# A change to a kernel

A Trainium2 kernel in raw Bass. Each change is traced through the code before it is run; then its result is given, and at the end why.

## The inputs

From the reference program:

~~~python
kernel_name = 'mk_vit_tower_postln_d1_tok_img256_r4_887709'
~~~

The reference program's inputs, by name, type and shape:

~~~text
x: float32 [4, 64, 128, 64]
L0_tok_W: float32 [64, 1152]
L0_attn_Wq: float32 [64, 64]
L0_attn_bq: float32 [64]
L0_attn_Wk: float32 [64, 64]
L0_attn_bk: float32 [64]
L0_attn_Wv: float32 [64, 64]
L0_attn_bv: float32 [64]
L0_ffn_Wq_pk: float32 [64, 512]
L0_ffn_pk_keys: float32 [2, 64, 8, 32]
L0_ffn_Wq: float32 [64, 512]
L0_ffn_keys_table: float32 [32768, 64]
L0_ffn_values_table: float32 [32768, 64]
L0_ffn_Wo: float32 [512, 64]
~~~

## The kernel

This version passes the check below. Lines that stand in the diff are not repeated here, as marked.

~~~python
# ... lines 1 to 7 stand in the diff
B, C, T, V = 4, 64, 128, 64
PATCH, STRIDE = 16, 8
N = T // STRIDE
S = V * N
P = 128
TPB = S // P
TILES = B * TPB
VT = P // N
D = 64
FREQS = PATCH // 2 + 1
H, NK, TOPK, DK = 8, 64, 16, 32
NKV = NK * NK
KV = 2 * D
SCALE = D ** -0.5
# ... lines 22 to 33 stand in the diff
            return ctx.enter_context(nc.sbuf_tensor(name, shape, dt))
        def ps(name, shape):
            return ctx.enter_context(nc.psum_tensor(name, shape, F32))
        def sem(name):
# ... lines 38 to 44 stand in the diff
        wqkv = sb("wqkv", [D + 1, 3, D])
        wpk = sb("wpk", [DK, 2 * H, D])
        keysT = sb("keysT", [DK, 2 * H, NK])
        msim = sb("msim", [D, 2 * H * NK])
        wffq = sb("wffq", [D, H * D])
        wo = sb("wo", [P, 4, D])
        k1T = sb("k1T", [D, S])
        v1 = sb("v1", [P, TPB, D])
        kT = sb("kT", [D, H, S])
        vs = sb("vs", [P, TPB, H, D])
        xin = sb("xin", [P, T * VT])
        hT = sb("hT", [D + 1, P])
        hn = sb("hn", [P, D])
        q1T = sb("q1T", [D, P])
        mask1 = sb("mask1", [P, S])
        mask2 = sb("mask2", [P, S])
        sm = sb("sm", [P, S])
        prob = sb("prob", [P, S])
        pT = sb("pT", [P, S])
        col = sb("col", [P, 16])
        y1 = sb("y1", [P, D])
        x1 = sb("x1", [P, D])
        x1c = sb("x1c", [P, D])
        x1T = sb("x1T", [D, P])
        sims = sb("sims", [P, 2, H, NK])
        rest = sb("rest", [P, 2, GROUP, NK])
        rs = sb("rs", [P, 2, GROUP, TOPK])
        ri = sb("ri", [P, 2, GROUP, TOPK], U32)
        code1 = sb("code1", [P, GROUP, TOPK])
        cs = sb("cs", [P, GROUP, CAND])
        cs2 = sb("cs2", [P, GROUP, CAND])
        cc = sb("cc", [P, GROUP, CAND])
        fs = sb("fs", [P, GROUP, TOPK])
# ... lines 78 to 96 stand in the diff
        psT = ps("psT", [P, S])
        psA = ps("psA", [P, 512])
        psK = ps("psK", [P, 512])
        psO = ps("psO", [P, H * D])
        psF = ps("psF", [P, 512])
        c_loaded = sem("c_loaded")
        zeroed = sem("zeroed")
        wtok_zeroed = sem("wtok_zeroed")
        prep_pe = sem("prep_pe")
        prep_act = sem("prep_act")
        x_loaded = sem("x_loaded")
        tok_done = sem("tok_done")
        hT_ready = sem("hT_ready")
        proj_done = sem("proj_done")
        qkv_ready = sem("qkv_ready")
        mask1_ready = sem("mask1_ready")
        mask2_ready = sem("mask2_ready")
        s1_done = sem("s1_done")
        s1_masked = sem("s1_masked")
        p1_ready = sem("p1_ready")
        p1T_done = sem("p1T_done")
        p1T_ready = sem("p1T_ready")
        pv1_done = sem("pv1_done")
        x1_ready = sem("x1_ready")
        x1T_done = sem("x1T_done")
        x1T_ready = sem("x1T_ready")
        sims_done = sem("sims_done")
        sims_ready = sem("sims_ready")
        fd_ready = sem("fd_ready")
        fe_ready = sem("fe_ready")
        routed = sem("routed")
# ... lines 128 to 134 stand in the diff
        qT_ready = sem("qT_ready")
        s2_done = sem("s2_done")
        s2_masked = sem("s2_masked")
        p2_ready = sem("p2_ready")
        p2T_done = sem("p2T_done")
        p2T_ready = sem("p2T_ready")
        pv2_done = sem("pv2_done")
        o_ready = sem("o_ready")
        oT_done = sem("oT_done")
        oT_ready = sem("oT_ready")
# ... lines 145 to 153 stand in the diff
            (ident[:], ident_d), (mask[:], mask_d), (iota[:].rearrange("p c k -> p (c k)"), iota_d),
            (hbase[:].rearrange("p h k -> p (h k)"), hbase_d), (dftm[:], dft),
            (wqkv[:], w_qkv), (wpk[:], w_pk), (keysT[:], keys), (wffq[:], w_q),
            (wo[:], w_o.rearrange("(c p) o -> p c o", p=P)),
        ]
        w_rows = w_tok.rearrange("o (r c) -> r o c", c=C)
        n_rows = 2 * FREQS
        block = ctx.enter_context(nc.Block())
        def tile_in_batch(t):
            return t % TPB
        def own(engine):
            engine.sem_inc(own_waits, 1)
        @block.sync
        def _(sp):
            def load_x(t):
                src = x[bass.ds(t, 1)].rearrange("o c s v -> (o c) s v")
                view = xin[:].rearrange("p (s v) -> p s v", v=VT)
                sp.dma_start(view[0:C], src).then_inc(x_loaded, 16)
                sp.dma_start(view[C:P, 0:T - STRIDE], src[:, STRIDE:T]).then_inc(x_loaded, 16)
# ... lines 173 to 178 stand in the diff
            for dst, src in consts:
                sp.dma_start(dst, src).then_inc(c_loaded, 16)
            sp.wait_ge(tok_done, 1)
            load_x(1)
            def store(t):
                sp.wait_ge(y_ready, t + 1)
# ... lines 185 to 196 stand in the diff
        def _(pool):
            nc.gpsimd.memset(vs[:], 0.0)
            nc.gpsimd.memset(kT[:], 0.0).then_inc(zeroed, 1)
            def gathers(t, first):
                for h in range(H):
                    if h % GROUP == 0:
                        pool.wait_ge(routed, 2 * t + h // GROUP + 1)
                    if not (first and h < SLOTS):
                        pool.wait_ge(combined, H * t + h - SLOTS + 1)
                    own(pool)
                    for k in range(TOPK):
                        pool.indirect_dma_start(
                            G[:, h % SLOTS, k, :], None, table,
                            bass.IndirectOffsetOnAxis(idx[:, h, k:k + 1], 0),
                        ).then_inc(gathered[h % SLOTS], 16)
            gathers(0, True)
            with pool.Fori(1, TILES) as t:
                gathers(t, False)
        @block.tensor
        def _(pe):
            def scores_T(done):
                for j in range(TPB):
                    last = pe.transpose(psT[:, j * P:(j + 1) * P], prob[:, j * P:(j + 1) * P], ident[:])
                last.then_inc(done, 1)
            pe.wait_ge(c_loaded, 16 * (2 + len(consts)))
            for o in range(D):
                pe.matmul(psS[:, o * STRIDE:(o + 1) * STRIDE], wtok[:, o, :], dftm[:], start=True, stop=True)
            for i in range(2 * H):
# ... lines 225 to 231 stand in the diff
                    last = pe.matmul(psA[0:D, 0:P], weff[:, s, :], xv[:, s], start=(s == 0), stop=(s == STRIDE - 1))
                last.then_inc(tok_done, 1)
                pe.wait_ge(hT_ready, t + 1)
                pe.matmul(psA[0:D, 128:256], wqkv[:, 0, :], hT[:], start=True, stop=True)
# ... lines 236 to 241 stand in the diff
                                     start=True, stop=True)
                last.then_inc(s1_done, 1)
                pe.wait_ge(p1_ready, t + 1)
                scores_T(p1T_done)
                pe.wait_ge(p1T_ready, t + 1)
                for j in range(TPB):
# ... lines 248 to 292 stand in the diff
                    last = pe.transpose(psT[:, c * P:(c + 1) * P], on[:, c * P:(c + 1) * P], ident[:])
                last.then_inc(oT_done, 1)
                pe.wait_ge(oT_ready, t + 1)
# ... lines 296 to 313 stand in the diff
            nc.scalar.copy(weff[:].rearrange("p s o -> p o s"), psS[:, 0:512].rearrange("p (o s) -> p o s", s=STRIDE))
            nc.scalar.copy(msim[:], psT[0:D, :])
            act.wait_ge(zeroed, 4)
            nc.scalar.copy(hn[:], ident[:, 0:D]).then_inc(prep_act, 1)
# ... lines 318 to 324 stand in the diff
                nc.scalar.copy(hT[0:D, :], psA[0:D, 0:P]).then_inc(hT_ready, 1)
                act.wait_ge(proj_done, t + 1)
                nc.scalar.mul(q1T[:], psA[0:D, 128:256], SCALE)
# ... lines 328 to 378 stand in the diff
                    ins.then_inc(s, 1)
# ... lines 380 to 391 stand in the diff
                link(nc.vector.bn_aggr(c[:, 10:12], c[:, 4:10]))
                v, y0, t = c[:, 13:14], c[:, 12:13], c[:, 14:15]
                link(nc.vector.tensor_scalar(v, c[:, 11:12], EPS, None, ALU.add))
                link(nc.vector.tensor_scalar(y0.bitcast(U32), v.bitcast(U32), -0.5, float(0x5F3759DF), ALU.mult, ALU.add))
                for _ in range(NEWTON):
                    link(nc.vector.scalar_tensor_tensor(out=t, in0=v, scalar=y0, in1=y0, op0=ALU.mult, op1=ALU.mult))
                    link(nc.vector.tensor_scalar(t, t, -0.5, 1.5, ALU.mult, ALU.add))
                    link(nc.vector.tensor_scalar(y0, y0, t, None, ALU.mult))
                return nc.vector.tensor_scalar(dst[:], y[:], c[:, 10:11], c[:, 12:13], ALU.subtract, ALU.mult)
            def masked_max(link, m, c):
                own(dve)
# ... lines 403 to 413 stand in the diff
                link(nc.vector.scalar_tensor_tensor(out=y1[:], in0=psF[:, 0:D], scalar=col[:, 3:4], in1=hn[:],
# ... lines 415 to 423 stand in the diff
                for a, g in rows:
                    last = nc.vector.max(rs[:, a, g, 0:8], sims[:, a, GROUP * r + g, :])
                link(last)
                own(dve)
                for a, g in rows:
                    nc.vector.max_index(ri[:, a, g, 0:8], rs[:, a, g, 0:8], sims[:, a, GROUP * r + g, :])
                for a, g in rows:
                    last = nc.vector.match_replace(rest[:, a, g, :], rs[:, a, g, 0:8], sims[:, a, GROUP * r + g, :], LOW)
                link(last)
                own(dve)
                for a, g in rows:
                    last = nc.vector.max(rs[:, a, g, 8:16], rest[:, a, g, :])
                link(last)
                own(dve)
# ... lines 438 to 447 stand in the diff
                        shape = [P, GROUP, nr, n_c]
                        ins = nc.vector.tensor_tensor(
                            dst[:, :, at:at + nr * n_c].rearrange("p g (r c) -> p g r c", c=n_c),
                            row[:, :, r0:r0 + nr, None].broadcast_to(shape),
# ... lines 452 to 459 stand in the diff
                link(last)
                own(dve)
                for g in range(GROUP):
                    nc.vector.max_index(pos[:, g, 0:8], fs[:, g, 0:8], cs[:, g, :])
                for g in range(GROUP):
                    last = nc.vector.match_replace(cs2[:, g, :], fs[:, g, 0:8], cs[:, g, :], LOW)
                link(last)
                own(dve)
                for g in range(GROUP):
                    last = nc.vector.max(fs[:, g, 8:16], cs2[:, g, :])
                link(last)
                nc.vector.tensor_tensor(fd[:], fs[:], fs[:, :, 0:1].broadcast_to([P, GROUP, TOPK]),
                                        ALU.subtract).then_inc(fd_ready, 1)
# ... lines 473 to 534 stand in the diff
    rows = []
    for half in range(2):
        angle = 2 * np.pi * f * (np.arange(STRIDE)[None, :] + STRIDE * half) / PATCH
        rows += [np.cos(angle) / np.sqrt(PATCH), -np.sin(angle) / np.sqrt(PATCH)]
# ... lines 539 to 550 stand in the diff
    dft, ident, strip, iota, hbase = shape_constants()
    a = np.ascontiguousarray
    qkv = np.stack([np.concatenate([np.asarray(w), np.asarray(b)[None, :]], 0) for w, b in
                    ((L0_attn_Wq, L0_attn_bq), (L0_attn_Wk, L0_attn_bk), (L0_attn_Wv, L0_attn_bv))], 1)
    arrays = {
        "x": a(np.asarray(x).reshape(B, C, T, TPB, VT).transpose(0, 3, 1, 2, 4).reshape(TILES, C, T, VT)),
        "w_tok": a(L0_tok_W),
        "w_qkv": a(qkv),
        "w_pk": a(np.asarray(L0_ffn_Wq_pk).reshape(D, 2 * H, DK).transpose(2, 1, 0)),
        "keys": a(np.asarray(L0_ffn_pk_keys).transpose(3, 0, 2, 1).reshape(DK, 2 * H, NK)),
# ... lines 561 to 567 stand in the diff
           for n, v in arrays.items()}
    out = nc.dram_tensor("out", (TILES, P, D), F32, kind="ExternalOutput").ap()
    build(nc, out=out, **aps)
    r = run_bass_kernel_spmd(nc, [arrays], core_ids=[0])
    return r.results[0]["out"].reshape(B, S, D)
~~~

## The check

Each version is built for the chip and then run in the instruction-level simulator with its race detector on. The run must end, and the outputs must be finite and agree with the reference within bounds. A version can fail by a data race, a semaphore race, a deadlock, NaN or inf, wrong values, a read of memory that it has not written, or a refusal by the build. The simulator fills memory that was never written with NaN and refuses most reads of bytes that still belong to an earlier tile. The race detector takes semaphore waits and drains, with what follows from them, as order. Queue order serves between TensorE's matmuls and transposes, except in the row-tile case below; on another engine it does not order a compute instruction's write after an earlier compute instruction's read, whatever the distance. It also counts as data races, when nothing orders them, two engines on one PSUM bank and 32-partition quadrant, reads included; two matmuls from different row tiles of one tiling mode into one bank and quadrant; and two Pool instructions in which different Q7 cores both read or both write the same 16 partitions, the cores being counted from each operand's start partition. A wait on an engine's compute instruction covers its earlier compute instructions. Most reads of SBUF or PSUM bytes last written under another tensor's name are refused, padding included.

## Change 1, to the kernel above

~~~diff
--- before.py
+++ after.py
@@ -1,7 +1,7 @@
 from contextlib import ExitStack
 import concourse.bass as bass
 from concourse import mybir
-F32, BF16, U32 = mybir.dt.float32, mybir.dt.bfloat16, mybir.dt.uint32
+F32, F16, U32 = mybir.dt.float32, mybir.dt.float16, mybir.dt.uint32
 ALU = mybir.AluOpType
 ACT = mybir.ActivationFunctionType
 AX_X = mybir.AxisListType.X
@@ -22,12 +22,16 @@
 EPS = 1e-5
 NEWTON = 3
 NORM_STEPS = 4 + 3 * NEWTON
+FRONT_STEPS = 3 + NORM_STEPS
+ROUTE_STEPS = 17
 NEG = -1e30
 LOW = -3e38
 SLOTS = 4
 GROUP = 4
 BLOCKS = [(0, 1, 16), (1, 1, 8), (2, 2, 5), (4, 4, 3), (8, 8, 1)]
 CAND = sum(nr * nc_ for _, nr, nc_ in BLOCKS)
+PLACES = -(-CAND // 8) * 8
+MID = NKV // 2
 def build(nc, x, w_tok, w_qkv, w_pk, keys, w_q, table, w_o, dft, ident_d, mask_d, iota_d, hbase_d, out):
     with ExitStack() as ctx:
         def sb(name, shape, dt=F32):
@@ -38,7 +42,7 @@
             return ctx.enter_context(nc.semaphore(name))
         ident = sb("ident", [P, P])
         mask = sb("mask", [P, S - P + S])
-        iota = sb("iota", [P, CAND, TOPK], BF16)
+        iota = sb("iota", [P, PLACES, TOPK], F16)
         hbase = sb("hbase", [P, H, TOPK])
         dftm = sb("dftm", [4 * FREQS, STRIDE])
         weff = sb("weff", [P, STRIDE, D])
@@ -78,19 +82,21 @@
         fd = sb("fd", [P, GROUP, TOPK])
         fe = sb("fe", [P, GROUP, TOPK])
         pos = sb("pos", [P, GROUP, TOPK], U32)
-        posb = sb("posb", [P, GROUP, TOPK], BF16)
-        eq = sb("eq", [P, GROUP, CAND, TOPK], BF16)
-        pick = sb("pick", [P, GROUP, CAND, TOPK])
+        posh = sb("posh", [P, GROUP, TOPK], F16)
+        eq = sb("eq", [P, GROUP, PLACES, TOPK], F16)
+        ccm = sb("ccm", [P, GROUP, PLACES, TOPK], F16)
+        picked = sb("picked", [P, GROUP, TOPK])
         fsum = sb("fsum", [P, 2, GROUP])
         idx = sb("idx", [P, H, TOPK], U32)
         wgt = sb("wgt", [P, H, TOPK])
         G = sb("G", [P, SLOTS, TOPK, KV])
         wtok = G[0:4 * FREQS].rearrange("p s k (h c) -> p (s k) (h c)", c=C)
-        kn = sb("kn", [P, D])
+        kvn = sb("kvn", [P, KV])
         qT = sb("qT", [D, H, P])
         on = sb("on", [P, H * D])
         oT = sb("oT", [P, 4, P])
-        col2 = sb("col2", [P, 16])
+        col2 = [sb(f"col2_{i}", [P, 4]) for i in range(2)]
+        colb = sb("colb", [P, 16])
         y2 = sb("y2", [P, D])
         yo = sb("yo", [P, D])
         psS = ps("psS", [P, S])
@@ -128,7 +134,8 @@
         gathered = [sem(f"gathered{i}") for i in range(SLOTS)]
         weighted = sem("weighted")
         combined = sem("combined")
-        kv_copied = sem("kv_copied")
+        kv_summed = sem("kv_summed")
+        v_ready = sem("v_ready")
         kT_done = sem("kT_done")
         kT_ready = sem("kT_ready")
         qT_done = sem("qT_done")
@@ -145,9 +152,13 @@
         wo_done = sem("wo_done")
         y_ready = sem("y_ready")
         stored = sem("stored")
+        yo_free = sem("yo_free")
+        cc_ready = sem("cc_ready")
+        ccm_ready = sem("ccm_ready")
         front_step = sem("front_step")
         route_step = sem("route_step")
         mix_step = sem("mix_step")
+        scores_step = sem("scores_step")
         own_waits = sem("own_waits")
         back_step = sem("back_step")
         consts = [
@@ -173,6 +184,7 @@
                 sp.dma_start(view[C:P, T - STRIDE:T],
                              src[:, T - 1:T].broadcast_to([C, STRIDE, VT])).then_inc(x_loaded, 16)
             load_x(0)
+            sp.sem_inc(yo_free, 1)
             sp.wait_ge(wtok_zeroed, 1)
             sp.dma_start(wtok[0:n_rows, :, 0:C], w_rows).then_inc(c_loaded, 16)
             sp.dma_start(wtok[n_rows:2 * n_rows, :, C:P], w_rows).then_inc(c_loaded, 16)
@@ -185,12 +197,12 @@
                 own(sp)
                 sp.dma_start(out[bass.ds(t, 1)].rearrange("o p d -> (o p) d"), yo[:]).then_inc(stored, 16)
                 sp.wait_ge(stored, 16 * t + 16)
-                own(sp)
+                sp.sem_inc(yo_free, 1)
             with sp.Fori(0, TILES - 2) as t:
-                store(t)
                 sp.wait_ge(tok_done, t + 2)
                 own(sp)
                 load_x(t + 2)
+                store(t)
             store(TILES - 2)
             store(TILES - 1)
         @block.gpsimd
@@ -225,7 +237,7 @@
                 last = pe.matmul(psT[0:D, i * NK:(i + 1) * NK], wpk[:, i, :], keysT[:, i, :], start=True, stop=True)
             last.then_inc(prep_pe, 1)
             pe.wait_ge(prep_act, 1)
-            def front(t):
+            def front_tokens(t):
                 pe.wait_ge(x_loaded, 48 * t + 48)
                 xv = xin[:].rearrange("p (n s v) -> p s v n", s=STRIDE, v=VT)
                 for s in range(STRIDE):
@@ -236,6 +248,7 @@
                 pe.matmul(psA[0:D, 256:384], wqkv[:, 1, :], hT[:], start=True, stop=True)
                 pe.matmul(psA[:, 384:448], hT[:], wqkv[:, 2, :], start=True, stop=True)
                 pe.transpose(psA[:, 448:512], hT[0:D, :], ident[0:D, 0:D]).then_inc(proj_done, 1)
+            def front_attention(t):
                 pe.wait_ge(qkv_ready, t + 1)
                 for j in range(2):
                     last = pe.matmul(psS[:, j * 512:(j + 1) * 512], q1T[:], k1T[:, j * 512:(j + 1) * 512],
@@ -248,45 +261,54 @@
                     last = pe.matmul(psF[:, 0:D], pT[:, j * P:(j + 1) * P], v1[:, j, :],
                                      start=(j == 0), stop=(j == TPB - 1))
                 last.then_inc(pv1_done, 1)
+            def front_scores(t):
                 pe.wait_ge(x1_ready, t + 1)
                 own(pe)
-                pe.transpose(psK[0:D, 256:384], x1[:], ident[:]).then_inc(x1T_done, 1)
+                pe.transpose(psF[0:D, 256:384], x1[:], ident[:]).then_inc(x1T_done, 1)
                 pe.wait_ge(x1T_ready, t + 1)
                 for j in range(2):
                     last = pe.matmul(psS[:, j * 512:(j + 1) * 512], x1T[:], msim[:, j * 512:(j + 1) * 512],
                                      start=True, stop=True)
                 last.then_inc(sims_done, 1)
+                pe.wait_ge(sims_ready, t + 1)
             def queries(t):
                 for h in range(H):
                     last = pe.matmul(psT[0:D, h * P:(h + 1) * P], wffq[:, h * D:(h + 1) * D], x1T[:],
                                      start=True, stop=True)
                 last.then_inc(qT_done, 1)
-            def mix(t, h, last_tile):
-                n = H * t + h + 1
-                pe.wait_ge(weighted, n)
-                for k in range(TOPK):
-                    last = pe.matmul(psK[:, 0:KV], ident[:], G[:, h % SLOTS, k, :],
-                                     start=(k == 0), stop=(k == TOPK - 1))
-                last.then_inc(combined, 1)
-                pe.wait_ge(kv_copied, n)
-                own(pe)
-                pe.transpose(psK[0:D, 128:256], kn[:], ident[:]).then_inc(kT_done, 1)
-                pe.wait_ge(kT_ready, n)
-                if h == 0:
-                    pe.wait_ge(qT_ready, t + 1)
-                    if not last_tile:
-                        pe.wait_ge(sims_ready, t + 2)
-                for j in range(2):
-                    last = pe.matmul(psS[:, j * 512:(j + 1) * 512], qT[:, h, :], kT[:, h, j * 512:(j + 1) * 512],
-                                     start=True, stop=True)
-                last.then_inc(s2_done, 1)
-                pe.wait_ge(p2_ready, n)
-                scores_T(p2T_done)
-                pe.wait_ge(p2T_ready, n)
-                for j in range(TPB):
-                    last = pe.matmul(psO[:, h * D:(h + 1) * D], pT[:, j * P:(j + 1) * P], vs[:, j, h, :],
-                                     start=(j == 0), stop=(j == TPB - 1))
-                last.then_inc(pv2_done, 1)
+                pe.wait_ge(qT_ready, t + 1)
+            def slot(new, old):
+                if old:
+                    t, h = old
+                    pe.wait_ge(kT_ready, H * t + h + 1)
+                    for j in range(2):
+                        last = pe.matmul(psS[:, j * 512:(j + 1) * 512], qT[:, h, :], kT[:, h, j * 512:(j + 1) * 512],
+                                         start=True, stop=True)
+                    last.then_inc(s2_done, 1)
+                if new:
+                    t, h = new
+                    pe.wait_ge(weighted, H * t + h + 1)
+                    rows = G[:, h % SLOTS].rearrange("p k d -> p (k d)")
+                    for k in range(4):
+                        last = pe.matmul(psK[:], ident[:], rows[:, k * 512:(k + 1) * 512], start=(k == 0), stop=(k == 3))
+                    last.then_inc(combined, 1)
+                if old:
+                    t, h = old
+                    pe.wait_ge(p2_ready, H * t + h + 1)
+                    scores_T(p2T_done)
+                if new:
+                    t, h = new
+                    pe.wait_ge(kv_summed, H * t + h + 1)
+                    own(pe)
+                    pe.transpose(psF[0:D, 128:256], kvn[:, 0:D], ident[:]).then_inc(kT_done, 1)
+                if old:
+                    t, h = old
+                    pe.wait_ge(p2T_ready, H * t + h + 1)
+                    pe.wait_ge(v_ready, H * t + h + 1)
+                    for j in range(TPB):
+                        last = pe.matmul(psO[:, h * D:(h + 1) * D], pT[:, j * P:(j + 1) * P], vs[:, j, h, :],
+                                         start=(j == 0), stop=(j == TPB - 1))
+                    last.then_inc(pv2_done, 1)
             def back(t):
                 pe.wait_ge(o_ready, H * t + H)
                 for c in range(4):
@@ -296,18 +318,29 @@
                 for c in range(4):
                     last = pe.matmul(psF[:, D:2 * D], oT[:, c, :], wo[:, c, :], start=(c == 0), stop=(c == 3))
                 last.then_inc(wo_done, 1)
-            def tile(t, last_tile):
-                queries(t)
-                if not last_tile:
-                    pe.wait_ge(qT_ready, t + 1)
-                    front(t + 1)
+            def tile(t, first_tile=False, last_tile=False):
                 for h in range(H):
-                    mix(t, h, last_tile)
-                back(t)
-            front(0)
-            with pe.Fori(0, TILES - 1) as t:
-                tile(t, False)
-            tile(TILES - 1, True)
+                    slot((t, h), (t, h - 1) if h else None if first_tile else (t - 1, H - 1))
+                    if h == 0:
+                        queries(t)
+                    if h == 1 and not first_tile:
+                        back(t - 1)
+                    if not last_tile:
+                        if h == 1:
+                            front_tokens(t + 1)
+                        if h == 2:
+                            front_attention(t + 1)
+                        if h == 3:
+                            front_scores(t + 1)
+            front_tokens(0)
+            front_attention(0)
+            front_scores(0)
+            tile(0, first_tile=True)
+            with pe.Fori(1, TILES - 1) as t:
+                tile(t)
+            tile(TILES - 1, last_tile=True)
+            slot(None, (TILES - 1, H - 1))
+            back(TILES - 1)
         @block.scalar
         def _(act):
             act.wait_ge(prep_pe, 1)
@@ -318,7 +351,7 @@
             def mask_for(t, dst, ready):
                 at = (TPB - 1) * P - tile_in_batch(t) * P
                 nc.scalar.copy(dst[:], mask[:, bass.ds(at, S)]).then_inc(ready, 1)
-            def front(t):
+            def front_tokens(t):
                 j = tile_in_batch(t)
                 mask_for(t, mask1, mask1_ready)
                 act.wait_ge(tok_done, t + 1)
@@ -328,51 +361,78 @@
                 nc.scalar.copy(k1T[:, bass.ds(j * P, P)], psA[0:D, 256:384])
                 nc.scalar.copy(v1[:, bass.ds(j, 1), :].rearrange("p o d -> p (o d)"), psA[:, 384:448])
                 nc.scalar.copy(hn[:], psA[:, 448:512]).then_inc(qkv_ready, 1)
+            def front_attention(t):
                 act.wait_ge(s1_masked, t + 1)
                 nc.scalar.activation(prob[:], sm[:], ACT.Exp, bias=col[:, 1:2], accum_out=col[:, 2:3]).then_inc(p1_ready, 1)
                 act.wait_ge(p1T_done, t + 1)
                 nc.scalar.copy(pT[:], psT[:]).then_inc(p1T_ready, 1)
+            def front_scores(t):
                 act.wait_ge(x1T_done, t + 1)
-                nc.scalar.copy(x1T[:], psK[0:D, 256:384]).then_inc(x1T_ready, 1)
+                nc.scalar.copy(x1T[:], psF[0:D, 256:384]).then_inc(x1T_ready, 1)
                 act.wait_ge(sims_done, t + 1)
                 nc.scalar.copy(sims[:].rearrange("p a h k -> p (a h k)"), psS[:]).then_inc(sims_ready, 1)
             def route(t, r):
+                act.wait_ge(cc_ready, 2 * t + r + 1)
+                nc.scalar.copy(ccm[:, :, 0:CAND, :], cc[:, :, :, None].broadcast_to([P, GROUP, CAND, TOPK])).then_inc(ccm_ready, 1)
                 act.wait_ge(fd_ready, 2 * t + r + 1)
                 nc.scalar.activation(fe[:], fd[:], ACT.Exp).then_inc(fe_ready, 1)
-            def mix(t, h):
-                n = H * t + h + 1
-                j = tile_in_batch(t)
-                act.wait_ge(combined, n)
-                nc.scalar.copy(kn[:], psK[:, 0:D])
-                nc.scalar.copy(vs[:, bass.ds(j, 1), h, :].rearrange("p o d -> p (o d)"), psK[:, D:KV]).then_inc(kv_copied, 1)
-                act.wait_ge(kT_done, n)
-                nc.scalar.copy(kT[:, h, bass.ds(j * P, P)], psK[0:D, 128:256]).then_inc(kT_ready, 1)
-                act.wait_ge(s2_masked, n)
-                nc.scalar.activation(prob[:], sm[:], ACT.Exp, bias=col2[:, 1:2], accum_out=col2[:, 2:3]).then_inc(p2_ready, 1)
-                act.wait_ge(p2T_done, n)
-                nc.scalar.copy(pT[:], psT[:]).then_inc(p2T_ready, 1)
-            def tile(t, last_tile):
+            def queries(t):
                 mask_for(t, mask2, mask2_ready)
                 act.wait_ge(qT_done, t + 1)
                 nc.scalar.mul(qT[:].rearrange("p h q -> p (h q)"), psT[0:D, :], SCALE).then_inc(qT_ready, 1)
-                if not last_tile:
-                    front(t + 1)
-                for h in range(H):
-                    mix(t, h)
-                    if h % GROUP == GROUP - 1 and not last_tile:
-                        route(t + 1, h // GROUP)
+            def slot(new, old):
+                if old:
+                    t, h = old
+                    c = col2[h % 2]
+                    act.wait_ge(s2_masked, H * t + h + 1)
+                    nc.scalar.activation(prob[:], sm[:], ACT.Exp, bias=c[:, 1:2], accum_out=c[:, 2:3]).then_inc(p2_ready, 1)
+                if new:
+                    t, h = new
+                    act.wait_ge(kv_summed, H * t + h + 1)
+                    nc.scalar.copy(vs[:, bass.ds(tile_in_batch(t), 1), h, :].rearrange("p o d -> p (o d)"),
+                                   kvn[:, D:KV]).then_inc(v_ready, 1)
+                if old:
+                    t, h = old
+                    act.wait_ge(p2T_done, H * t + h + 1)
+                    nc.scalar.copy(pT[:], psT[:]).then_inc(p2T_ready, 1)
+                if new:
+                    t, h = new
+                    act.wait_ge(kT_done, H * t + h + 1)
+                    nc.scalar.copy(kT[:, h, bass.ds(tile_in_batch(t) * P, P)], psF[0:D, 128:256]).then_inc(kT_ready, 1)
+            def back(t):
                 act.wait_ge(oT_done, t + 1)
                 nc.scalar.copy(oT[:].rearrange("p c q -> p (c q)"), psT[:, 0:512]).then_inc(oT_ready, 1)
-            front(0)
-            for r in range(2):
-                route(0, r)
-            with act.Fori(0, TILES - 1) as t:
-                tile(t, False)
-            tile(TILES - 1, True)
+            def tile(t, first_tile=False, last_tile=False):
+                for h in range(H):
+                    slot((t, h), (t, h - 1) if h else None if first_tile else (t - 1, H - 1))
+                    if h == 0:
+                        queries(t)
+                    if h == 1 and not first_tile:
+                        back(t - 1)
+                    if not last_tile:
+                        if h == 1:
+                            front_tokens(t + 1)
+                        if h == 2:
+                            front_attention(t + 1)
+                        if h == 3:
+                            front_scores(t + 1)
+                        if h == 4 or h == 6:
+                            route(t + 1, (h - 4) // 2)
+            front_tokens(0)
+            front_attention(0)
+            front_scores(0)
+            route(0, 0)
+            route(0, 1)
+            tile(0, first_tile=True)
+            with act.Fori(1, TILES - 1) as t:
+                tile(t)
+            tile(TILES - 1, last_tile=True)
+            slot(None, (TILES - 1, H - 1))
+            back(TILES - 1)
         @block.vector
         def _(dve):
-            def steps(s, per_call, call):
-                k = [0]
+            def steps(s, per_call, call, first=0, last=None):
+                k = [first]
                 def link(ins):
                     k[0] += 1
                     assert k[0] <= per_call
@@ -380,12 +440,13 @@
                     dve.wait_ge(s, per_call * call + k[0])
                     return ins
                 def closed():
-                    assert k[0] == per_call, k
+                    assert k[0] == (per_call if last is None else last), k
                 return link, closed
             nc.vector.memset(wtok, 0.0).then_inc(wtok_zeroed, 1)
             nc.vector.memset(k1T[:], 0.0).then_inc(zeroed, 1)
             nc.vector.memset(v1[:], 0.0).then_inc(zeroed, 1)
-            nc.vector.memset(hT[D:D + 1, :], 1.0).then_inc(zeroed, 1)
+            nc.vector.memset(hT[D:D + 1, :], 1.0)
+            nc.vector.memset(ccm[:], 0.0).then_inc(zeroed, 1)
             def norm(link, y, c, dst):
                 link(nc.vector.bn_stats(c[:, 4:10], y[:]))
                 own(dve)
@@ -403,11 +464,14 @@
                 link(nc.vector.tensor_tensor_reduce(out=sm[:], in0=psS[:], in1=m[:], scale=1.0, scalar=LOW,
                                                     op0=ALU.add, op1=ALU.max, accum_out=c[:, 0:1]))
                 return nc.vector.tensor_scalar(c[:, 1:2], c[:, 0:1], -1.0, None, ALU.mult)
-            def front(t):
-                link, closed = steps(front_step, 3 + NORM_STEPS, t)
+            def front_attention(t):
+                link, closed = steps(front_step, FRONT_STEPS, t, 0, 1)
                 dve.wait_ge(s1_done, t + 1)
                 dve.wait_ge(mask1_ready, t + 1)
                 masked_max(link, mask1, col).then_inc(s1_masked, 1)
+                closed()
+            def front_scores(t):
+                link, closed = steps(front_step, FRONT_STEPS, t, 1)
                 dve.wait_ge(p1_ready, t + 1)
                 link(nc.vector.reciprocal(col[:, 3:4], col[:, 2:3]))
                 dve.wait_ge(pv1_done, t + 1)
@@ -415,9 +479,9 @@
                                                     op0=ALU.mult, op1=ALU.add))
                 norm(link, y1, col, x1).then_inc(x1_ready, 1)
                 closed()
-            def route(t, r):
-                link, closed = steps(route_step, 13, 2 * t + r)
-                rows = [(a, g) for a in range(2) for g in range(GROUP)]
+            rows = [(a, g) for a in range(2) for g in range(GROUP)]
+            def route_keys(t, r):
+                link, closed = steps(route_step, ROUTE_STEPS, 2 * t + r, 0, 6)
                 if r == 0:
                     dve.wait_ge(sims_ready, t + 1)
                     own(dve)
@@ -438,10 +502,7 @@
                 for a, g in rows:
                     last = nc.vector.max_index(ri[:, a, g, 8:16], rs[:, a, g, 8:16], rest[:, a, g, :])
                 link(last)
-                link(nc.vector.scalar_tensor_tensor(
-                    out=code1[:].rearrange("p g k -> p (g k)"), in0=ri[:, 1].rearrange("p g k -> p (g k)"),
-                    scalar=float(NK), in1=hbase[:, GROUP * r:GROUP * r + GROUP].rearrange("p g k -> p (g k)"),
-                    op0=ALU.mult, op1=ALU.add))
+                link(nc.vector.tensor_scalar(code1[:], ri[:, 1], float(NK), float(-MID), ALU.mult, ALU.add))
                 def pairs(dst, row, column):
                     at = 0
                     for r0, nr, n_c in BLOCKS:
@@ -452,8 +513,11 @@
                             column[:, :, None, 0:n_c].broadcast_to(shape), ALU.add)
                         at += nr * n_c
                     return ins
-                pairs(cs, rs[:, 0], rs[:, 1])
-                link(pairs(cc, ri[:, 0], code1[:]))
+                pairs(cc, ri[:, 0], code1[:]).then_inc(cc_ready, 1)
+                link(pairs(cs, rs[:, 0], rs[:, 1]))
+                closed()
+            def route_pairs(t, r):
+                link, closed = steps(route_step, ROUTE_STEPS, 2 * t + r, 6, 11)
                 own(dve)
                 for g in range(GROUP):
                     last = nc.vector.max(fs[:, g, 0:8], cs[:, g, :])
@@ -473,62 +537,96 @@
                 for g in range(GROUP):
                     last = nc.vector.max_index(pos[:, g, 8:16], fs[:, g, 8:16], cs2[:, g, :])
                 link(last)
-                link(nc.vector.tensor_copy(posb[:], pos[:]))
-                shape = [P, GROUP, CAND, TOPK]
-                nc.vector.tensor_tensor(eq[:], posb[:, :, None, :].broadcast_to(shape),
-                                        iota[:, None, :, :].broadcast_to(shape), ALU.is_equal)
+                link(nc.vector.tensor_copy(posh[:], pos[:]))
+                closed()
+            def route_rows(t, r):
+                link, closed = steps(route_step, ROUTE_STEPS, 2 * t + r, 11)
+                heads = slice(GROUP * r, GROUP * (r + 1))
+                shape = [P, GROUP, PLACES, TOPK]
+                link(nc.vector.tensor_tensor(eq[:], posh[:, :, None, :].broadcast_to(shape),
+                                             iota[:, None, :, :].broadcast_to(shape), ALU.is_equal))
+                dve.wait_ge(ccm_ready, 2 * t + r + 1)
+                link(nc.vector.tensor_tensor(eq[:], eq[:], ccm[:], ALU.mult))
                 dve.wait_ge(fe_ready, 2 * t + r + 1)
-                link(nc.vector.tensor_reduce(fsum[:, 0, :], fe[:], AX_X, ALU.add))
+                nc.vector.tensor_reduce(fsum[:, 0, :], fe[:], AX_X, ALU.add)
+                n = PLACES
+                for _ in range(3):
+                    n //= 2
+                    link(nc.vector.tensor_tensor(eq[:, :, 0:n, :], eq[:, :, 0:n, :], eq[:, :, n:2 * n, :], ALU.add))
                 nc.vector.reciprocal(fsum[:, 1, :], fsum[:, 0, :])
-                link(nc.vector.tensor_tensor(pick[:], eq[:], cc[:, :, :, None].broadcast_to(shape), ALU.mult))
-                nc.vector.tensor_tensor(wgt[:, GROUP * r:GROUP * (r + 1), :], fe[:],
-                                        fsum[:, 1, :, None].broadcast_to([P, GROUP, TOPK]), ALU.mult)
-                with nc.allow_low_precision(reason="whole numbers below 2**15"):
-                    nc.vector.tensor_reduce(idx[:, GROUP * r:GROUP * (r + 1), :],
-                                            pick[:].rearrange("p g c k -> p g k c"), AX_X, ALU.add).then_inc(routed, 1)
+                link(nc.vector.tensor_reduce(picked[:], eq[:, :, 0:n, :].rearrange("p g c k -> p g k c"), AX_X, ALU.add))
+                nc.vector.tensor_tensor(wgt[:, heads, :], fe[:], fsum[:, 1, :, None].broadcast_to([P, GROUP, TOPK]), ALU.mult)
+                nc.vector.tensor_tensor(idx[:, heads, :], picked[:], hbase[:, heads, :], ALU.add).then_inc(routed, 1)
                 closed()
-            def mix(t, h):
-                n = H * t + h + 1
-                link, closed = steps(mix_step, 2, n - 1)
-                dve.wait_ge(gathered[h % SLOTS], 16 * TOPK * (2 * t + h // SLOTS + 1))
-                dve.wait_ge(routed, 2 * t + h // GROUP + 1)
-                g = G[:, h % SLOTS]
-                nc.vector.tensor_tensor(g, g, wgt[:, h, :, None].broadcast_to([P, TOPK, KV]), ALU.mult).then_inc(weighted, 1)
-                dve.wait_ge(s2_done, n)
-                if h == 0:
+            def slot(new, old, older):
+                if new:
+                    t, h = new
+                    dve.wait_ge(routed, 2 * t + h // GROUP + 1)
+                    dve.wait_ge(gathered[h % SLOTS], 16 * TOPK * (2 * t + h // SLOTS + 1))
+                    g = G[:, h % SLOTS]
+                    nc.vector.tensor_tensor(g, g, wgt[:, h, :, None].broadcast_to([P, TOPK, KV]), ALU.mult).then_inc(weighted, 1)
+                if older:
+                    t, h = older
+                    c = col2[h % 2]
+                    link, closed = steps(mix_step, 1, H * t + h)
+                    dve.wait_ge(p2_ready, H * t + h + 1)
+                    link(nc.vector.reciprocal(c[:, 3:4], c[:, 2:3]))
+                    dve.wait_ge(pv2_done, H * t + h + 1)
+                    nc.vector.tensor_scalar(on[:, h * D:(h + 1) * D], psO[:, h * D:(h + 1) * D], c[:, 3:4], None,
+                                            ALU.mult).then_inc(o_ready, 1)
+                    closed()
+                if old:
+                    t, h = old
+                    link, closed = steps(scores_step, 1, H * t + h)
+                    dve.wait_ge(s2_done, H * t + h + 1)
                     dve.wait_ge(mask2_ready, t + 1)
-                masked_max(link, mask2, col2).then_inc(s2_masked, 1)
-                dve.wait_ge(p2_ready, n)
-                link(nc.vector.reciprocal(col2[:, 3:4], col2[:, 2:3]))
-                dve.wait_ge(pv2_done, n)
-                nc.vector.tensor_scalar(on[:, h * D:(h + 1) * D], psO[:, h * D:(h + 1) * D], col2[:, 3:4], None,
-                                        ALU.mult).then_inc(o_ready, 1)
-                closed()
-            def back(t, last_tile):
+                    masked_max(link, mask2, col2[h % 2]).then_inc(s2_masked, 1)
+                    closed()
+                if new:
+                    t, h = new
+                    dve.wait_ge(combined, H * t + h + 1)
+                    nc.vector.tensor_reduce(kvn[:], psK[:].rearrange("p (k d) -> p d k", d=KV), AX_X, ALU.add)\
+                        .then_inc(kv_summed, 1)
+            def back(t):
                 link, closed = steps(back_step, 1 + NORM_STEPS, t)
-                if last_tile:
-                    dve.wait_ge(stored, 16 * t)
                 dve.wait_ge(wo_done, t + 1)
                 link(nc.vector.tensor_tensor(y2[:], psF[:, D:2 * D], x1c[:], ALU.add))
-                norm(link, y2, col2, yo).then_inc(y_ready, 1)
+                dve.wait_ge(yo_free, t + 1)
+                norm(link, y2, colb, yo).then_inc(y_ready, 1)
                 closed()
-            def tile(t, last_tile):
-                dve.wait_ge(x1_ready, t + 1)
-                nc.vector.tensor_copy(x1c[:], x1[:])
-                if not last_tile:
-                    front(t + 1)
+            def tile(t, first_tile=False, last_tile=False):
                 for h in range(H):
-                    mix(t, h)
-                    if h % GROUP == GROUP - 1 and not last_tile:
-                        route(t + 1, h // GROUP)
-                back(t, last_tile)
+                    slot((t, h), (t, h - 1) if h else None if first_tile else (t - 1, H - 1),
+                         (t, h - 2) if h > 1 else None if first_tile else (t - 1, H - 2 + h))
+                    if h == 1 and not first_tile:
+                        back(t - 1)
+                    if h == 1:
+                        dve.wait_ge(x1_ready, t + 1)
+                        nc.vector.tensor_copy(x1c[:], x1[:])
+                    if not last_tile:
+                        if h == 2:
+                            front_attention(t + 1)
+                        if h == 3:
+                            front_scores(t + 1)
+                        if h == 4 or h == 6:
+                            route_keys(t + 1, (h - 4) // 2)
+                            route_pairs(t + 1, (h - 4) // 2)
+                        if h == 5 or h == 7:
+                            route_rows(t + 1, (h - 5) // 2)
             dve.wait_ge(c_loaded, 16 * (2 + len(consts)))
-            front(0)
+            front_attention(0)
+            front_scores(0)
             for r in range(2):
-                route(0, r)
-            with dve.Fori(0, TILES - 1) as t:
-                tile(t, False)
-            tile(TILES - 1, True)
+                route_keys(0, r)
+                route_pairs(0, r)
+                route_rows(0, r)
+            tile(0, first_tile=True)
+            with dve.Fori(1, TILES - 1) as t:
+                tile(t)
+            tile(TILES - 1, last_tile=True)
+            slot(None, (TILES - 1, H - 1), (TILES - 1, H - 2))
+            slot(None, None, (TILES - 1, H - 1))
+            back(TILES - 1)
 def shape_constants():
     import numpy as np
     f = np.arange(FREQS)[:, None]
@@ -539,12 +637,11 @@
     dft = np.concatenate(rows, 0).astype(np.float32)
     ident = np.eye(P, dtype=np.float32)
     strip = np.where(np.arange(2 * S - P)[None, :] <= S - P + np.arange(P)[:, None], 0.0, NEG).astype(np.float32)
-    iota = np.broadcast_to(np.arange(CAND)[None, :, None], (P, CAND, TOPK)).reshape(P, -1)
-    hbase = np.broadcast_to((NKV * np.arange(H))[None, :, None], (P, H, TOPK)).reshape(P, -1).astype(np.float32)
+    iota = np.broadcast_to(np.arange(PLACES)[None, :, None], (P, PLACES, TOPK)).reshape(P, -1).astype(np.float16)
+    hbase = np.broadcast_to((MID + NKV * np.arange(H))[None, :, None], (P, H, TOPK)).reshape(P, -1).astype(np.float32)
     return dft, ident, strip, iota, hbase
 def kernel(x, L0_tok_W, L0_attn_Wq, L0_attn_bq, L0_attn_Wk, L0_attn_bk, L0_attn_Wv, L0_attn_bv,
            L0_ffn_Wq_pk, L0_ffn_pk_keys, L0_ffn_Wq, L0_ffn_keys_table, L0_ffn_values_table, L0_ffn_Wo):
-    import ml_dtypes
     import numpy as np
     import concourse.bacc as bacc
     from concourse.bass_utils import run_bass_kernel_spmd
@@ -561,7 +658,7 @@
         "w_q": a(L0_ffn_Wq),
         "table": a(np.concatenate([np.asarray(L0_ffn_keys_table), np.asarray(L0_ffn_values_table)], 1)),
         "w_o": a(L0_ffn_Wo),
-        "dft": dft, "ident_d": ident, "mask_d": strip, "iota_d": iota.astype(ml_dtypes.bfloat16), "hbase_d": hbase,
+        "dft": dft, "ident_d": ident, "mask_d": strip, "iota_d": iota, "hbase_d": hbase,
     }
     nc = bacc.Bacc("TRN2", target_bir_lowering=False, num_devices=1)
     aps = {n: nc.dram_tensor(n, v.shape, mybir.dt.from_np(v.dtype), kind="ExternalInput").ap()
~~~

### Trace

1. The hunks, in order.
- `BF16` becomes `F16`. CAND stays 16+8+10+12+8 = 54; new constants: `PLACES` = 56, `MID` = 2048, `FRONT_STEPS` = 16, `ROUTE_STEPS` = 17.
- SBUF: `iota`, `posh`, `eq`, `ccm` are fp16; `picked`, `kvn`, `col2[0..1]` and `colb` are new; `pick` and `kn` go.
- New semaphores: `kv_summed`, `v_ready`, `yo_free`, `cc_ready`, `ccm_ready`, `scores_step`.
- SP: `yo_free` increments; `store(t)` moves after `load_x(t + 2)`.
- PE, ACT, DVE: `front` is split, `mix` becomes the pipelined `slot`, and the x1 and key transposes move from psK to psF.
- DVE: `route` is split in three, the index selection runs in fp16, and `kvn` is reduced from psK.
- Host: `iota` spans `PLACES`, `hbase` gains `MID`.

2. Link counts. Front: 1 link in `masked_max`; then reciprocal, y1 and 13 in `norm` give 16. `route_keys`: four links over `last`, code1 and `pairs(cs...)` give 6. `route_pairs`: max, match_replace, max, max_index, posh give 11. `route_rows`: eq, mult, three halvings and picked give 17. All asserts hold.

3. Numbers. `code1` = ri1·64 − 2048 spans −2048 to 1984, and `cc` spans −2048 to 2047, exact in fp16. Columns 54 and 55 of `ccm` come from `memset(ccm[:], 0.0)`. The halvings run 56, 28, 14, 7 with one nonzero per column. `idx` = picked + 2048 + 4096·h equals the old index. `zeroed` still totals 4 (kT, k1T, v1, ccm). The last increment also covers the `hT` row memset. `tensor_reduce` into `picked` and `kvn` writes fp32.

4. Space. `pick` (4·54·16·4 = 13,824 B) goes and `ccm` (7,168 B) arrives, so SBUF shrinks. No PSUM tensor is added.

5. Key/value sum. Four 512-column matmuls into psK, one bank, sum rows k, k+4, k+8, k+12; the reduce over `p d k` adds the remaining four. Can the next group overwrite psK early? It waits on `weighted` n+1, which DVE issues after `kv_summed` n, and a wait covers earlier instructions of that engine. Does the `kvn` write pass the readers of head h−1? It waits on `combined` h. PE issues that after the h−1 transpose and after waiting on `kT_ready` h−1, which ACT raises after its `vs` copy of h−1. Both readers are covered.

6. psF is one bank with four users: columns 0:64 (pv1), 64:128 (wo), 128:256 (key transpose), 256:384 (x1 transpose). The Trainium skill, "PSUM — Partial Sum Buffer", states that two engines on one bank and quadrant collide even at disjoint columns and even read against read. Each pair is tested.
- ACT kT copy of head h−1 against the PE transpose of head h: `pe.wait_ge(kT_ready, ...)` opens the slot.
- `back(t-1)` at h = 1: the wo matmuls wait on `oT_ready`, raised after the ACT kT copy of head 1. The DVE read of `psF[:, D:2 * D]` waits on `wo_done`. The next transpose, head 2, waits on `kv_summed`, which DVE raises after its `back`.
- h = 2: pv1 waits on `p1T_ready`, raised by ACT after the kT copy of head 2. Ordered.

7. Slot h = 3 is the remaining case. The DVE order in `tile` is `front_attention(t + 1)` after slot 2, then slot 3, then `front_scores(t + 1)`. That function holds `dve.wait_ge(pv1_done, t + 1)` and then `scalar_tensor_tensor(out=y1[:], in0=psF[:, 0:D], ...)`. For tile 0 this is `front_scores(1)`:
- The last DVE instruction of slot (0,3) raises `kv_summed` to 4.
- PE passes `pe.wait_ge(kv_summed, H * t + h + 1)` at 4 and issues `pe.transpose(psF[0:D, 128:256], kvn[:, 0:D], ident[:])`, which writes quadrants 0 and 1 of psF.
- DVE meanwhile waits on `p1_ready` ≥ 2 and `pv1_done` ≥ 2, both met during h = 2. It links the reciprocal and reads `psF[:, 0:D]` on all 128 partitions.
Is the read ordered against that write? DVE's latest PE waits are `s2_done` and `combined` = 4. PE raises both before the transpose in `slot`. `kT_done` is awaited only by ACT. In the other direction, PE's wait at 4 covers DVE instructions up to the reduce, and the y1 read comes after it. The first PE wait that covers the read is `x1_ready`, after the slot. The second line of that DVE call is left out, but it only carries `op0`, `op1`; the following line is printed. Nothing orders the two accesses.
The ACT copy `psF[0:D, 128:256]` after `kT_done` = 4 is likewise unordered against the same DVE read. In the old code these transposes used psK, which DVE did not read. The same pair recurs in tile 15 (`kv_summed` 124) and tile 30 (244); tile 31 has no front.

8. Is anything met earlier? Prologue: `front_scores(0)` has no key transposes near it. The x1 transpose waits on `x1_ready`, after the DVE read of psF.
- psT: `queries(0)` follows the prologue's `sims_ready` wait, which covers the ACT `pT` copy, and ends with `qT_ready`. In later tiles it follows pv2's `p2T_ready` wait.
- psS: s1 of tile 1 follows slot 2, where `p2_ready` implies `s2_masked`. s2 in slot 3 follows `p1_ready`.
- `pT`: ACT's p1 copy waits on `p1T_done`, issued after pv2 of the slot. `prob` is rewritten after ACT waited on the preceding transpose.
- `sm`: DVE's s1 write waits on `s1_done`, which follows PE's `p2_ready` wait.
- psO: head h−2 is read into `on` in slot h after `pv2_done`. The next pv2, head h−1, waits on `p2T_ready`, which descends from `s2_masked` h−1, raised after that read.
These close.

9. Deadlock check on tile 0. DVE slot 1 waits on `s2_done` 1, which needs `kT_ready` 1 and `queries(0)`; both come from slot 0. `routed` for tile 1, group 0 is raised at h = 5, and those gathers also need `combined` 5 to 8, reached by slot 7. SP starts `yo_free` at 1, so `back(0)` passes; `store(0)` follows `tok_done` 2, raised at h = 1 of tile 0. `load_x(t+2)` now waits only on `tok_done` t+2, and `store(t)` blocks SP until `y_ready` t+1 in tile t+1 at h = 1, ahead of PE's need for the following load. No cycle appears before step 7's point.

10. Weighing. The build constraints, counts and arithmetic hold, and no hang precedes tile 0, slot 3. There the DVE read of `psF[:, 0:D]` has no semaphore order against the PE write and the ACT read of `psF[0:D, 128:256]`, in one bank and quadrants 0 and 1. The missing order is present on every schedule and in 31 tiles. A refusal of the fp16 elementwise operations by the builder is not shown by any printed line. The forecast is a PSUM bank conflict on psF, reported as a data race.

Verdict before the run: it fails with a data race (chance of passing: 4 in 100).

### Result

The version failed with a data race.

~~~text
PsumBankConflict: PSUM bank conflict (core 0): DVE READ(psF) and the earlier PE WRITE(psF) both use PSUM bank 7, partitions 0-31, and nothing orders them: the earlier instruction is PE instruction #217 and engine DVE is only synchronized with PE instructions through #208.
Prior Instruction I-1214 :  PE Matmult out=[dt.float32@psF_set+128:[[512, 64], [1, 128]]] in=[dt.float32@ident_set:[[128, 128], [1, 128]], dt.float32@kvn_set:[[128, 128], [1, 64]]] start_tensor_calc=True stop_tensor_calc=True is_transpose=True tile_size=(128, 64) tile_position=(0, 0)  update:S[kT_done]++1
Current Instruction I-2764 : DVE TensorScalarPtr wait:S[pv1_done]>=2 out=[dt.float32@y1_set:[[64, 128], [1, 64]]] in=[dt.float32@psF_set:[[512, 128], [1, 64]], dt.float32@col_set+3:[[16, 128], [1, 1]], dt.float32@hn_set:[[64, 128], [1, 64]]] op0=AluOpType.mult reverse0=False op1=AluOpType.add reverse1=False apply_transpose=False is_tensor_scalar_addr=False is_scalar_tensor_tensor=True is_tensor_tensor_scan=False negate_second_output=False  update:S[front_step]++1
~~~

## Trying a fix

Step 7 found this: PE #217 is slot (0, 3)'s `kvn` transpose into psF, and the DVE `TensorScalarPtr` with `pv1_done` >= 2 is `front_scores(1)`, synchronized only through #208. The read must follow ACT's `kT_ready` copy too; waiting for that copy orders both accesses.

~~~diff
--- before.py
+++ after.py
@@ -608,4 +608,5 @@
                             front_attention(t + 1)
                         if h == 3:
+                            dve.wait_ge(kT_ready, H * t + h + 1)
                             front_scores(t + 1)
                         if h == 4 or h == 6:
~~~

ACT raises `kT_ready` = 8t + 4 after waiting on `kT_done`, so the DVE read follows both key accesses; the next psF write waits on `x1_ready`. No cycle appears: PE and ACT need only `s2_masked` and `kv_summed` from DVE's slot 3, already issued. Counts and space stay unchanged. The remaining risk is a fault after tile 0, slot 3, in routing or at the loop's edges; tracing those paths shows none. Chance of passing: 87 in 100.

The patched version passed the check.

The run confirms that the DVE wait on `kT_ready` cures the fault, though the patched version was not run on a chip. The forecast's "need only `s2_masked` and `kv_summed`" is false: PE also waits on `weighted`, likewise already issued. Beyond the accesses at fault, the wait holds back the reciprocal, which reads no PSUM, so it could stand after that.

## Why change 1 failed

PSUM accesses by different engines must be ordered by bank and 32-partition quadrant, not by address. The Trainium skill, "PSUM — Partial Sum Buffer", states this rule.

The same DVE read stood in the original kernel. It was safe there: both transposes went to psK, and PE ran the whole front, with its wait on `x1_ready`, before the key transposes of the tile.

By that page, the fault shows on a chip too when the two accesses overlap in time: it raises `PSUM_COLLISION` and the reader mostly gets wrong data.

The trace in hindsight. Step 7 decided it. Its counts hold on recount: `kv_summed` 4, 124 and 244, over 31 tiles.

One statement in step 7 is false: "The second line of that DVE call is left out". That line, `op0=ALU.mult, op1=ALU.add))`, is printed as context in the diff, so the finding rested on no left-out line.

Step 6's "Each pair is tested" is false too. At h = 3 the x1 transpose into `psF[0:D, 256:384]` waits on `x1_ready` from DVE, which in the failing version does not cover ACT's copy of head 3 out of `psF[0:D, 128:256]`. PE waits on that copy's `kT_ready` only in the next slot. This conflict was not reported. The patched version orders it as well, because `x1_ready` is now raised after DVE's wait on `kT_ready`.

The ACT-against-DVE conflict of step 7 was not reported either, and the same wait orders it. The doubt of step 10 about the fp16 operations is settled for the build, which accepted them.

To carry over. When a change moves a PSUM output into a tensor that another engine reads or writes, or re-pipelines the stages around it, list every access to that bank in each engine's new order and find an order through waits between any two accesses of different engines that share a quadrant. Disjoint columns of one bank and quadrant give no protection.
